# A change to a kernel

A Trainium2 kernel in Tile. Each change is traced through the code before it is run; then its result is given, and at the end why.

## The inputs

From the reference program:

~~~python
kernel_name = 'mk_macaron_d4_jaxref_r8_46a4c3'
~~~

The reference program's inputs, by name, type and shape:

~~~text
L0_attn_x: float32 [2, 1024, 128]
L0_attn_log_A: float32 [128]
L0_attn_B_w: float32 [128, 128]
L0_attn_B_b: float32 [128]
L0_attn_C_w: float32 [128, 128]
L0_attn_C_b: float32 [128]
L0_ffn_cn_w1: float32 [128, 128]
L0_ffn_cn_b1: float32 [128]
L0_ffn_cn_w2: float32 [128, 64]
L0_ffn_cn_b2: float32 [64]
L0_ffn_cn_w3: float32 [64, 32]
L0_ffn_cn_b3: float32 [32]
L0_ffn_cn_w4: float32 [32, 1]
L0_ffn_cn_b4: float32 [1]
L0_ffn_gc_w1: float32 [128, 64]
L0_ffn_gc_b1: float32 [64]
L0_ffn_gc_w2: float32 [64, 32]
L0_ffn_gc_b2: float32 [32]
L0_ffn_gc_w3: float32 [32, 1]
L0_ffn_gc_b3: float32 [1]
L0_ffn_adaptive_range: float32 [1]
L1_attn_Wq: float32 [128, 128]
L1_attn_bq: float32 [128]
L1_attn_Wk: float32 [128, 128]
L1_attn_bk: float32 [128]
L1_attn_Wv: float32 [128, 128]
L1_attn_bv: float32 [128]
L1_attn_Wo: float32 [128, 128]
L1_attn_bo: float32 [128]
L1_ffn_router_w: float32 [128, 8]
L1_ffn_up_w: float32 [7, 128, 512]
L1_ffn_gate_w: float32 [7, 128, 512]
L1_ffn_down_w: float32 [7, 512, 128]
L1_ffn_shared_up_w: float32 [128, 512]
L1_ffn_shared_gate_w: float32 [128, 512]
L1_ffn_shared_down_w: float32 [512, 128]
L2_attn_norm_w: float32 [128]
L2_attn_norm_b: float32 [128]
L2_attn_qkv_w: float32 [384, 128]
L2_attn_qkv_b: float32 [384]
L2_attn_proj_w: float32 [128, 128]
L2_attn_proj_b: float32 [128]
L2_ffn_w1_w: float32 [512, 128]
L2_ffn_w1_s: float32 [512]
L2_ffn_w2_w: float32 [512, 128]
L2_ffn_w2_s: float32 [512]
L2_ffn_h1_w: float32 [512, 512]
L2_ffn_h1_s: float32 [512]
L2_ffn_h2_w: float32 [512, 512]
L2_ffn_h2_s: float32 [512]
L2_ffn_w3_w: float32 [128, 512]
L2_ffn_w3_s: float32 [128]
L3_attn_norm1_w: float32 [128]
L3_attn_norm2_w: float32 [128]
L3_attn_g_wq: float32 [128, 128]
L3_attn_g_kv_down: float32 [128, 32]
L3_attn_g_k_up: float32 [32, 32]
L3_attn_g_v_up: float32 [32, 32]
L3_attn_g_wo: float32 [128, 128]
L3_attn_l_wq: float32 [128, 128]
L3_attn_l_wk: float32 [128, 32]
L3_attn_l_wv: float32 [128, 32]
L3_attn_l_wo: float32 [128, 128]
L3_ffn_Wg: float32 [128, 32]
L3_ffn_W1: float32 [32, 128, 64]
L3_ffn_W2: float32 [32, 64, 128]
L3_ffn_W3: float32 [32, 128, 64]
L3_ffn_Ws1: float32 [128, 128]
L3_ffn_Ws2: float32 [128, 128]
L3_ffn_Ws3: float32 [128, 128]
~~~

## The kernel

This version passes the check below. Parts that the changes do not touch are left out, as marked.

~~~python
from contextlib import ExitStack
import numpy as np
import concourse.bass as bass
import concourse.tile as tile
from concourse import bass_utils, mybir
from concourse.bass import ds, ts
F32 = mybir.dt.float32
F32R = mybir.dt.float32r
BF16 = mybir.dt.bfloat16
I32 = mybir.dt.int32
AF = mybir.ActivationFunctionType
ALU = mybir.AluOpType
# ... lines 13 to 15 left out
T = 2048
NT = 16
D = 128
CH = 4
LN_EPS = 1e-5
NB = 22
# ... lines 22 to 27 stand in the diff
    def add(self, name, a):
        a = np.asarray(a)
        if a.ndim == 1:
            a = a[:, None]
        self.at[name] = (self.n, a.shape[0], a.shape[1])
        self.parts.append(a)
        self.n += a.shape[1]
    def array(self):
        out = np.zeros((128, self.n), np.float32)
        for (o, r, c), a in zip(self.at.values(), self.parts):
            out[:r, o : o + c] = a
        return out
def rep(v, rows=128):
    return np.ascontiguousarray(np.broadcast_to(np.asarray(v).reshape(1, -1), (rows, np.asarray(v).size)))
def host_layout(i):
# ... lines 43 to 74 left out
    packs["pa"] = a
# ... lines 76 to 105 left out
    e.add("nb", f["L2_attn_norm_b"])
    e.add("wqk", f["L2_attn_qkv_w"][:256].T)
    e.add("bqk", rep(f["L2_attn_qkv_b"][:256]))
# ... lines 109 to 133 left out
    n.add("go", f["L3_attn_g_wo"])
    n.add("lqkv", np.concatenate([f["L3_attn_l_wq"][:, hq], f["L3_attn_l_wk"][:, hk], f["L3_attn_l_wv"]], axis=1))
    n.add("lo", f["L3_attn_l_wo"])
    for key, base in (("grope", 1000000.0), ("lrope", 10000.0)):
# ... lines 138 to 141 left out
        n.add(key, cs.reshape(8, 128, 16).transpose(1, 0, 2).reshape(128, 128))
# ... lines 143 to 147 left out
    def hid(w):
# ... lines 149 to 153 left out
    extra = {"ident": np.eye(128, dtype=np.float32), "l1up": cols(up), "l1gate": cols(gate), "l1down": hid(down)}
    extra["l2w"] = np.concatenate(
        [f["L2_ffn_w1_w"].T, f["L2_ffn_w2_w"].T]
        + [hid(np.ascontiguousarray(f[f"L2_ffn_{n}_w"].T)) for n in ("h1", "h2", "w3")],
        axis=1,
    )
    def pairs(w):
        return w.reshape(16, 2, 128, 64).transpose(2, 0, 3, 1).reshape(128, 2048)
    w1, w3 = pairs(f["L3_ffn_W1"]), pairs(f["L3_ffn_W3"])
    w2 = f["L3_ffn_W2"].reshape(16, 2, 64, 128).transpose(2, 1, 0, 3).reshape(128, 2048)
    parts = [w[:, 512 * g : 512 * g + 512] for g in range(4) for w in (w1, w3, w2)]
    extra["l3w"] = np.concatenate(parts + [f["L3_ffn_Ws1"], f["L3_ffn_Ws3"], f["L3_ffn_Ws2"]], axis=1)
    arrays = {n: p.array() for n, p in packs.items()}
# ... lines 167 to 172 stand in the diff
        self.const = self.pool("const", 1)
        self.st = self.pool("st", 4)
        self.lnp = self.pool("lnp", 1)
        self.uid = 0
        self.pool_copy = False
        self.side = self.l1cx = self.l2cx = self.l3cx = self.nacx = self.hl = self.akcx = None
        self.work, self.rest = "left", "right"
    def mark(self, label):
        pass
    def tp(self, name, bufs, **k):
        if k.get("space") is not DRAM:
# ... lines 184 to 187 left out
    def psum(self, shape=(128, 512), dt=F32, tag="ps", bufs=None):
        self.uid += 1
        bufs = self.ps_bufs if bufs is None else bufs
        return self.ps.tile(list(shape), dt, name=f"{tag}_{self.uid}", tag=tag, bufs=bufs)
    def t(self, pool, tag, shape, dt=F32, bufs=None):
        self.uid += 1
        k = {} if bufs is None else {"bufs": bufs}
        return pool.tile(list(shape), dt, name=f"{tag}_{self.uid}", tag=tag, **k)
    def load_pack(self, pool, name, engines=None):
# ... lines 197 to 199 left out
        def get(key):
            o, r, c = self.at[name][key]
            return tl[:r, o : o + c]
        return get
    def setup(self):
        nc = self.nc
        self.X = self.const.tile([128, NT, D], F32, name="X")
        xv = self.ins["x"].rearrange("(t p) d -> p t d", p=128)
        for c in range(CH):
            nc.scalar.dma_start(self.X[:, 4 * c : 4 * c + 4, :], xv[:, 4 * c : 4 * c + 4, :])
        self.ident = self.const.tile([128, 128], F32, name="ident")
        nc.sync.dma_start(self.ident, self.ins["ident"])
    def finish(self):
        ov = self.out.rearrange("(t p) d -> p t d", p=128)
        for c in range(CH):
            self.nc.sync.dma_start(ov[:, 4 * c : 4 * c + 4, :], self.X[:, 4 * c : 4 * c + 4, :])
    def rsqrt_steps(self, v, n, eps, mul=1.0):
        V = self.nc.vector
# ... lines 218 to 240 left out
    def all(self, steps):
        while True:
            try:
                next(steps)
# ... lines 245 to 248 left out
    def ln_steps(self, x, n, out):
        V = self.nc.vector
        st = self.t(self.st, "ln_st", [128, n, 6])
        mv = self.t(self.st, "ln_mv", [128, n, 2])
        for i in range(n):
            yield "V", 202, 0
            V.bn_stats(st[:, i, :], x[:, i, :])
        for i in range(n):
            yield "V", 75, 0
            V.bn_aggr(mv[:, i, :], st[:, i, :])
        r = yield from self.rsqrt_steps(mv[:, :, 1], n, LN_EPS)
        for i in range(n):
            yield "V", 256, 0
            V.tensor_scalar(out[:, i, :], x[:, i, :], mv[:, i, 0:1], r[:, i : i + 1], ALU.subtract, ALU.mult)
    def ln_tok(self, *a):
        self.all(self.ln_steps(*a))
    def timed(self, *streams, spare=()):
        free, now = {}, 0
        live = [[0, next(s, self), s, 0] for s in streams] + [[0, ("P", 0), s, 0] for s in spare]
        while True:
# ... lines 269 to 274 left out
            live = [r for r in live if r[1] is not self]
            if all(r[2] in spare for r in live):
                return
            at, _, i = min((max(r[0], free.get(r[1][0], 0)), r[3], i) for i, r in enumerate(live) if r[1] is not None)
            r = live[i]
            eng, took = r[1][:2]
# ... lines 281 to 290 left out
    def ln_T(self, c):
        y = self.t(self.lnp, "ln_y", [128, 4, D])
        self.ln_tok(self.X[:, 4 * c : 4 * c + 4, :], 4, y)
        return self.transposes(y, 4)
    def l0_prep(self, c):
        nc = self.nc
        A = self.A = self.load_pack(c, "pa")
# ... lines 298 to 305 left out
        sg = c.tile([128, 1], F32, name="l0_sg")
# ... lines 307 to 313 left out
    def l0_turned(self, P, b, k, engine="A", sums=None):
        c = 2 * b + k
        ln = self.t(P, f"ln{c}", [128, 4, D])
# ... lines 317 to 321 left out
        self.nc.scalar.activation(y, p, AF.Copy, accum_out=sums)
        return y
    def l0_ffn(self, P, b, k, sh):
        nc, A = self.nc, self.A
        mm = nc.tensor.matmul
        V, S = nc.vector, nc.scalar
# ... lines 328 to 335 left out
        for cyc in range(3):
            sw = tile("S", [128, 512])
# ... lines 338 to 345 left out
            if cyc == 0 and k == 1:
# ... lines 347 to 354 left out
                g1 = self.t(self.st, "l0_g1", [64, 1])
# ... lines 356 to 396 left out
            base = tile("ln", [128, 4, D]).rearrange("p t d -> p (t d)")
# ... lines 398 to 406 left out
        xs = self.X[:, 4 * c : 4 * c + 4, :].rearrange("p n f -> p (n f)")
        yield "V", 600
        V.scalar_tensor_tensor(xs, p, 0.5, xs, ALU.mult, ALU.add)
    def l0_attn(self, P, b, k, sh):
        nc, A = self.nc, self.A
        mm = nc.tensor.matmul
        c = 2 * b + k
        y = yield from self.l0_turned(P, b, k)
        xs = self.X[:, 4 * c : 4 * c + 4, :]
# ... lines 416 to 432 left out
        xs = xs.rearrange("p n f -> p (n f)")
        yield "V", 600
        nc.vector.tensor_tensor(xs, xs, q, ALU.add)
    def l0(self):
# ... lines 437 to 441 left out
        with self.tp("l0w", 1) as W, self.tp("l0", 1) as P:
# ... lines 443 to 452 left out
            def loads():
                for _ in pre:
                    yield "D", 5000
            E = mybir.EngineType
            with self.tc.manual_schedule(engines={E.PE, E.Activation, E.DVE}):
                self.timed(loads(), *(chunk(b, k) for b in range(2) for k in range(2)))
    def tick(self):
        if self.side is not None and next(self.side, self) is self:
            self.side = None
    def rush(self):
        while self.side is not None:
            self.tick()
# ... lines 465 to 468 left out
    def split(self, hi, lo, src, hi_eng, lo_eng):
        if hi_eng is self.nc.scalar:
            hi_eng.copy(hi, src)
        else:
            hi_eng.tensor_copy(hi, src)
        lo_eng.tensor_tensor(lo, src, hi.bitcast(F32), ALU.subtract)
    def mm3(self, out, wh, wl, xh, xl, start=True, stop=True):
        mm = self.nc.tensor.matmul
        mm(out, wh, xh, start=start, stop=False)
        mm(out, wh, xl, start=False, stop=False)
        mm(out, wl, xh, start=False, stop=stop)
# ... lines 480 to 482 left out
        P = self.l1cx.enter_context(self.tp("l1w", 1, side=side))
# ... lines 484 to 509 left out
        P = self.l1cx.enter_context(self.tp("l1w2", 1, side=side))
# ... lines 511 to 521 left out
    def l1_heads(self, side, keep=2):
        P = self.l1hP = self.l1cx.enter_context(self.tp("l1h", 1, side=side))
        self.lgs = P.tile([128, NT, 8], F32, name="lgs")
        self.hl, self.l1keep = {}, keep
    def l1_head(self, c, tiles=None):
        nc, P = self.nc, self.l1hP
        y, yt = tiles or (self.t(P, "y", [128, 4, D], bufs=1), self.t(P, "yt", [128, 512], bufs=1))
# ... lines 529 to 534 left out
        Q = P if c < self.l1keep else self.l1aP
        yh = Q.tile([128, 512], F32R, name=f"yh{c}")
        yl = Q.tile([128, 512], F32R, name=f"yl{c}")
# ... lines 538 to 547 left out
        self.hl[c] = yh, yl
    def l1_ffn(self, then=None):
        nc = self.nc
        mm = nc.tensor.matmul
        V = nc.vector
# ... lines 553 to 561 left out
        with ExitStack() as cx:
# ... lines 563 to 613 left out
                nb = P1.tile([128, 8], F32, name="nb")
                yield "V", 200
                V.tensor_reduce(nb, cmp, AX.X, ALU.add)
                end = P1.tile([128, 8], F32, name="end")
# ... lines 618 to 688 left out
                src = P1.tile([128, NB], I32, name="src")
# ... lines 690 to 697 left out
                be = P1.tile([1, NB, 7], F32, name="be")
# ... lines 699 to 783 left out
            def turn(j, r, h):
                hp = self.transposes(h, 4)
                ht = self.t(P, "ht", [128, 512])
                nc.scalar.copy(ht, hp)
                return j, r, ht
# ... lines 789 to 807 left out
            def loads():
                for _ in ups:
                    yield "D", 3000
            heads = [self.l1_head(c) for c in range(CH) if c not in hl]
            self.timed(loads(), *heads, route(), spare=(every,))
            got, hid, ready = [fetch(0), fetch(1)], [], []
# ... lines 814 to 850 left out
        P = self.akcx.enter_context(self.tp("ak", 1, side="right"))
# ... lines 852 to 856 left out
    def l1_attn(self):
        nc = self.nc
        mm = nc.tensor.matmul
        V, S = nc.vector, nc.scalar
        S1, S2, AV, PT, LAG = 3, 3, 1, 9, 116
        self.pool_copy = False
        with ExitStack() as cx:
# ... lines 864 to 879 left out
            sg = P1.tile([128, 8, 2, 4, 32], F32, name="stg")
# ... lines 881 to 887 left out
            def qkv(b):
                qk = self.t(P, "qk", [128, 8, 256])
                qks[b] = qk
                vp = vps[b]
                for c in range(2):
                    yp = self.ln_T(2 * b + c)
# ... lines 894 to 922 left out
            def prep(u, parts=1):
                b, g = u // 4, u % 4
                kp = kpads[u % 2]
                src = qks[b].rearrange("p t (w h d) -> p t w h d", w=2, d=8)[:, :, :, 4 * g : 4 * g + 4, :]
# ... lines 927 to 979 left out
            def pass2(u):
# ... lines 981 to 984 left out
                for a in range(2):
                    av = self.psum(tag="av", bufs=AV)
                    end = 512 * a + 512
# ... lines 988 to 1035 left out
            first = (n for u in range(8) for n in pass1(u))
# ... lines 1037 to 1039 left out
            ahead, last, done = (v for it in (q0, p0) for v in it), 0, 0
            while at2 < 8 * 144:
                if at1 < 8 * 144 and at1 - at2 < (30 if at2 < 40 else LAG):
                    u, at = at1 // 144, at1 % 144
                    if at1 == 40 or (at == 0 and u):
                        self.weave(ahead)
                        ahead, last, done = (prep(u + 1) if u < 7 else iter(())), at1, 0
# ... lines 1047 to 1050 left out
                    elif at1 - last >= (10 if done < 6 else 6) and (done < 6 or at > LAG + 8):
                        last = at1
# ... lines 1053 to 1071 left out
        V = self.nc.vector
# ... lines 1073 to 1084 left out
    def proj_tok(self, P, o, t0, w, bias=None, X=None):
# ... lines 1086 to 1088 left out
        nc.scalar.copy(oT, p)
        xs = (self.X if X is None else X)[:, t0 : t0 + 4, :]
        if bias is not None:
            nc.gpsimd.tensor_tensor(xs, xs, bias.unsqueeze(1).to_broadcast([128, 4, 128]), ALU.add)
# ... lines 1093 to 1095 left out
        xf = xs.rearrange("p n f -> p (n f)")
        nc.vector.tensor_tensor(xf, xf, q, ALU.add)
    def feat_out(self, P, yT, c, X=None):
        p = self.transposes(yT.rearrange("p (n f) -> p n f", f=128), 4)
        xs = (self.X if X is None else X)[:, 4 * c : 4 * c + 4, :].rearrange("p n f -> p (n f)")
        self.nc.vector.tensor_tensor(xs, xs, p, ALU.add)
    def l2_first(self, side):
        nc = self.nc
        self.l2cx = ExitStack()
        P = self.l2cx.enter_context(self.tp("l2w", 1, side=side))
        self.H = self.load_pack(P, "ph")
        self.E = self.load_pack(P, "pe")
        s3 = P.tile([128, 1], F32, name="l2s3")
        nc.gpsimd.tensor_scalar(s3, self.H("w3s"), 0.5, None, ALU.mult)
        self.l2s3 = s3
        self.w2 = P.tile([128, 5632], F32R, name="l2W")
        self.ne2 = P.tile([128, 11], F32, name="l2ne")
        self.lossy = P.tile([1, 1], I32, name="l2lossy")
        def steps():
            for i in range(11):
# ... lines 1116 to 1118 left out
                nc.scalar.copy(h, t)
                nc.vector.tensor_tensor(t, t, h.bitcast(F32), ALU.not_equal)
                nc.vector.tensor_reduce(self.ne2[:, i : i + 1], t, AX.X, ALU.max)
                yield
            m = P.tile([128, 1], F32, name="l2m")
            nc.vector.tensor_reduce(m, self.ne2, AX.X, ALU.max)
            p = self.psum()
            nc.tensor.transpose(p[0:1, 0:128], m, self.ident)
            n = P.tile([1, 1], F32, name="l2n")
            nc.vector.tensor_reduce(n, p[0:1, 0:128], AX.X, ALU.max)
            nc.vector.tensor_copy(self.lossy, n)
            yield
        return steps()
    def l2(self):
# ... lines 1133 to 1138 left out
        lossy = nc.values_load(
            self.lossy[0:1, 0:1], min_val=0, max_val=1, skip_runtime_bounds_check_because="the maximum of zeros and ones"
        )
        with self.tc.If(lossy == 0) as cmp:
# ... lines 1143 to 1147 left out
    def l2_arm(self, lossy):
        nc = self.nc
        V, S = nc.vector, nc.scalar
        H = self.H
        with ExitStack() as cx:
            WH, WL = self.w2, None
            if lossy:
                PW = cx.enter_context(self.tp("l2w2", 1, side="right"))
                WL = PW.tile([128, 5632], F32R, name="l2WL")
                for o in range(0, 5632, 512):
                    w = slice(o, o + 512)
                    t = self.t(PW, "t", [128, 512], bufs=2)
                    nc.sync.dma_start(t, self.ins["l2w"][:, w])
# ... lines 1161 to 1251 stand in the diff
        mm = nc.tensor.matmul
        def ps():
            return self.psum(tag="pa", bufs=2)
        hT = self.t(P, "hT", [128, 1024], bufs=1)
        sp = self.psum(tag="sp", bufs=1)
        for c in range(2):
# ... lines 1258 to 1317 stand in the diff
        P = self.l3P = self.l3cx.enter_context(self.tp("l3w", 1, side=side))
        self.M = self.load_pack(P, "pm")
        ltf = P.tile([128, 128], F32, name="ltf")
        nc.gpsimd.memset(ltf, 1.0)
        nc.gpsimd.affine_select(
# ... lines 1323 to 1331 left out
        self.gD = [dp.tile([32, 512], F32, name=f"gates{c}") for c in range(CH)]
        self.routed, self.w3 = {}, {}
# ... lines 1334 to 1337 left out
    def l3_steps(self, P, g):
        nc = self.nc
        H, L, n = self.w3[g]
        for o in range(0, 3 * n, 512):
            w = min(512, 3 * n - o)
            t = self.t(P, "ld", [128, 512], bufs=3)
            nc.sync.dma_start(t[:, :w], self.ins["l3w"][:, 1536 * g + o : 1536 * g + o + w])
            lo = nc.vector if o // 512 % 2 else nc.gpsimd
            self.split(H[:, o : o + w], L[:, o : o + w], t[:, :w], nc.scalar, lo)
            yield
    def l3_room(self, c):
        self.routed[c] = [self.t(self.l3P, f"y{x}", [128, 512], F32R, bufs=2) for x in "hl"]
    def l3_route(self, c, ps, P=None):
        nc, M, P = self.nc, self.M, P or self.l3P
        V, S = nc.vector, nc.scalar
# ... lines 1353 to 1367 stand in the diff
        l3 = lg[:, 0:128].rearrange("p (t e) -> p t e", e=32)
        def sm(tag, shape=(128, 4, 32), dt=F32):
            return self.t(P, tag, list(shape), dt, bufs=1)
# ... lines 1371 to 1420 stand in the diff
    def l3_ffn(self, then=iter(())):
        nc = self.nc
        V, S = nc.vector, nc.scalar
        mm = nc.tensor.matmul
        if not self.l3cx:
            self.l3_first("left")
            self.weave(self.l3_steps(self.l3P, 0))
        with ExitStack() as cx:
            PW = cx.enter_context(self.tp("l3w2", 1, side="left"))
            P = cx.enter_context(self.tp("l3b", 2, side="right"))
            for g in range(1, 5):
                self.l3_room3(PW, g)
            self.side = (v for g in range(1, 5) for v in self.l3_steps(PW, g))
            def weights(e, k):
                H, L, n = self.w3[e // 4]
                w = slice(n * k + 128 * (e % 4), n * k + 128 * (e % 4) + 128)
                return H[:, w], L[:, w]
            acc = {}
            gates = {}
            def gate(n):
                c, e = divmod(n, 17)
                if c < CH and e < 16:
# ... lines 1443 to 1445 left out
            def hidden(c, e):
                yh, yl = self.routed[c]
                h1 = self.psum(tag="h13", bufs=4)
                self.mm3(h1, *weights(e, 0), yh, yl)
                h3 = self.psum(tag="h13", bufs=4)
                self.mm3(h3, *weights(e, 1), yh, yl)
                sg = self.t(P, "sg", [128, 512], bufs=3)
                S.activation(sg, h1, AF.Silu)
                h = self.t(P, "h", [128, 512], bufs=3)
                if e < 16:
                    V.tensor_tensor(sg, sg, gates.pop(17 * c + e), ALU.mult)
                V.tensor_tensor(h, sg, h3, ALU.mult)
                hh = self.t(P, "hh", [128, 512], F32R, bufs=3)
                hl = self.t(P, "hl", [128, 512], F32R, bufs=3)
                self.split(hh, hl, h, S, nc.gpsimd)
                return c, e, hh, hl
            def result(c, e, hh, hl):
                if e == 0:
                    acc[c] = self.psum(tag="acc", bufs=1)
                self.mm3(acc[c], *weights(e, 2), hh, hl, start=(e == 0), stop=(e == 16))
                if e == 16:
                    yT = self.t(P, "yT", [128, 512], bufs=1)
                    S.activation(yT, acc[c], AF.Copy, scale=0.5)
# ... lines 1469 to 1475 stand in the diff
                gate(n)
            lag = []
            for c in range(CH):
                ahead = route(c + 1) if c + 1 < CH and c + 1 not in self.routed else iter(())
                for e in range(17):
                    lag.append(hidden(c, e))
                    gate(17 * c + e + GATES - 1)
                    if len(lag) > 2:
                        result(*lag.pop(0))
                    if e > 2:
                        next(ahead, None)
                    if e % 3 and 17 * c + e > 20:
                        next(then, None)
                    self.tick()
                for _ in ahead:
# ... lines 1491 to 1493 left out
            for _ in then:
# ... lines 1495 to 1497 left out
    def l3_attn_first(self, side):
        nc = self.nc
        V = nc.vector
        self.nacx = ExitStack()
        P = self.naP = self.nacx.enter_context(self.tp("na0", 1, side=side))
        N = self.N = self.load_pack(P, "pn")
        self.sg = P.tile([128, 4, 5, 4, 32], F32, name="sg")
        nc.gpsimd.memset(self.sg, 0.0)
        self.nb = [self.l3_batch(P, 0)]
# ... lines 1507 to 1514 left out
    def l3_batch(self, P, b):
        nc = self.nc
        R = P.tile([128, 8, D], F32, name=f"R{b}")
# ... lines 1518 to 1523 left out
    def l3_heads(self, n, b):
        nc, N, P, sg = self.nc, self.N, self.naP, self.sg
        V, S = nc.vector, nc.scalar
        mm = nc.tensor.matmul
        rope = N("lrope" if n else "grope").rearrange("p (t w d) -> p t w d", t=8, w=2)
        R, kp, vp, qs = self.nb[b]
        def tile(tag, shape):
            return self.t(P, tag, shape, bufs=1)
        for c in range(2):
            r4 = R[:, 4 * c : 4 * c + 4, :]
            if n == 0:
                self.ln_tok(self.X[:, 8 * b + 4 * c : 8 * b + 4 * c + 4, :], 4, r4)
# ... lines 1536 to 1546 left out
            a = tile("a", [128, 4, D])
            V.tensor_tensor(a, r4, rs.unsqueeze(2).to_broadcast([128, 4, D]), ALU.mult)
            yield
            yp = self.transposes(a, 4)
            y = tile("y", [128, 512])
            S.copy(y, yp)
            qk = tile("qk", [128, 4, 160])
            yield
            for i in range(4):
# ... lines 1556 to 1558 left out
                S.copy(vp[:, ti, 0:36].rearrange("p (h d) -> p h d", d=9)[:, :, 0:8], p[:, 160:192].rearrange("p (h d) -> p h d", d=8))
# ... lines 1560 to 1600 left out
    def l3_attn(self):
        nc = self.nc
        V, S = nc.vector, nc.scalar
        mm = nc.tensor.matmul
# ... lines 1605 to 1608 left out
        N = self.N
        with ExitStack() as cx:
# ... lines 1611 to 1626 left out
            def out(n, b, g, av, a):
                ot = ots[n, b]
                self.attn_half(P, av, ot[:, 4 * a : 4 * a + 4], g, V if n == 0 else S)
                if g == 3:
                    R = self.nb[b][0]
                    self.proj_tok(P, ot[:, 4 * a : 4 * a + 4, :], 4 * a, N("lo" if n else "go"), X=R)
                    if n:
                        t0 = 8 * b + 4 * a
                        xs = self.X[:, t0 : t0 + 4, :]
# ... lines 1636 to 1639 left out
            def whole(b, g):
                if g == 0:
                    ots[0, b] = self.t(P, "ot", [128, 8, 128])
                _, kp, _, qs = self.nb[b]
                for a in range(2):
                    av = self.psum(tag="av", bufs=AV)
                    end = 512 * a + 512
                    for kc in range(4 * a + 3, -1, -1):
                        n = min(end - 128 * kc, 512)
                        w = max(n, 256)
                        pts = []
                        for j in range(4):
                            p = self.psum(tag="s2", bufs=S2)
                            mm(p[:, 0:w], kp[:, g, 128 * kc : 128 * kc + 128], qs[:, j, end - w : end], start=True, stop=True)
                            pt = self.t(P, "pt", [128, 512], bufs=10)
                            S.activation(pt[:, 0:n], p[:, w - n : w], AF.Exp, scale=sc)
# ... lines 1656 to 1665 left out
                            pts.append(pt)
# ... lines 1667 to 1669 left out
                        owed.append(
# ... lines 1671 to 1674 left out
                    owed.append(lambda av=av, a=a: out(0, b, g, av, a))
            def near(b, g):
                if g == 0:
                    ots[1, b] = self.t(P, "ot", [128, 8, 128])
                _, kp, _, qs = self.nb[b]
                avs = {}
                for kc in range(7, -1, -1):
# ... lines 1682 to 1687 left out
                    for jj in range(2):
# ... lines 1689 to 1698 left out
                        S.activation(half, p.rearrange("p (w q) -> p w q", w=2)[:, :, o : o + n], AF.Exp, scale=sc)
# ... lines 1700 to 1706 left out
                    for a in (1, 0):
                        lo, hi = max(q0, 512 * a), min(512 * a + 512, q0 + n)
                        if lo < hi:
                            owed.append(
# ... lines 1711 to 1714 left out
                        if kc == 3 * a:
                            owed.append(lambda av=avs[a], a=a: out(1, b, g, av, a))
            def beside(main, it, every):
                for k, _ in enumerate(main):
                    if k % every == every - 1:
                        next(it, None)
                    self.tick()
                for _ in it:
                    pass
            S2, AV, KEEP = 4, 2, 2
            beside((v for g in range(4) for v in whole(0, g)), self.l3_heads(0, 1), 7)
            settle()
            beside((v for g in range(4) for v in whole(1, g)), self.l3_heads(1, 0), 7)
            settle()
            beside((v for g in range(4) for v in near(0, g)), self.l3_heads(1, 1), 2)
# ... lines 1730 to 1736 stand in the diff
        self.nacx.close()
        self.nacx = None
STAGES = ["l0", "l1_ffn", "l1_attn", "l1_ffn2", "l2", "l3_ffn1", "l3_attn", "l3_ffn"]
def build(tc, ins, out, at, stages=None):
    with ExitStack() as ctx:
        net = Net(tc, ctx, ins, out, at)
        net.setup()
        for s in STAGES if stages is None else stages:
            with net.tp("ps", 1, space=PSUM) as net.ps:
                net.ps_bufs = {"l1_attn": 1, "l2": 5, "l3_ffn": 3, "l3_ffn1": 3, "l3_attn": 2}.get(s, 8)
# ... lines 1747 to 1751 left out
def kernel(**inputs):
    import concourse.bacc as bacc
    from concourse.bass_utils import run_bass_kernel_spmd
    arrays, at = host_layout(inputs)
# ... lines 1756 to 1761 left out
    out = nc.dram_tensor("out_0_dram", (T, D), F32, kind="ExternalOutput").ap()
    with tile.TileContext(nc) as tc:
        build(tc, ins, out, at)
    r = run_bass_kernel_spmd(nc, [feeds], core_ids=[0])
    return r.results[0]["out_0_dram"].reshape(np.asarray(inputs["L0_attn_x"]).shape)
~~~

## The check

Each version is built for the chip and then run in the instruction-level simulator with its race detector on. The run must end, and the outputs must be finite and agree with the reference within bounds. A version can fail by a data race, a semaphore race, a deadlock, NaN or inf, wrong values, a read of memory that it has not written, or a refusal by the build. The simulator fills memory that was never written with NaN and refuses most reads of bytes that still belong to an earlier tile. Tile gives a tile its slot at its first write; tiles of one tag take their slots in the order in which the code first writes them, while other ready work may be reordered; a deadlock over slots is found when the kernel is built.

## Change 1, to the kernel above

~~~diff
--- before.py
+++ after.py
@@ -22,6 +22,7 @@
 LATENCY = 127
 START = 7700, 7700, 11700, 13700
 GATES = 4
+PAIRS = 14
 class Pack:
     def __init__(self):
         self.at, self.parts, self.n = {}, [], 0
@@ -167,6 +168,76 @@
     arrays.update(extra)
     arrays["x"] = f["L0_attn_x"].reshape(T, D)
     return arrays, {n: p.at for n, p in packs.items()}
+class Step:
+    def __init__(self, prio, after, eng=None, ns=0, fn=None, gen=None, take=(), give=()):
+        self.prio, self.after = prio, [a for a in after if a is not None]
+        self.eng, self.ns, self.fn, self.gen, self.take, self.give = eng, ns, fn, gen, take, give
+        self.at = self.end = None
+class Plan:
+    def __init__(self):
+        self.steps, self.prio = [], 0
+    def ring(self, size):
+        return {"size": size, "taken": []}
+    def buffer(self, ring):
+        return {"ring": ring, "readers": 0, "free": None}
+    def add(self, eng, ns, fn, after=(), take=(), give=(), prio=None):
+        for g in give:
+            g["readers"] += 1
+        self.steps.append(Step(self.prio if prio is None else prio, after, eng, ns, fn, None, take, give))
+        return self.steps[-1]
+    def chain(self, gen, after=(), prio=None):
+        self.steps.append(Step(self.prio if prio is None else prio, after, gen=gen))
+        return self.steps[-1]
+    def ready(self, s):
+        if s.at is None:
+            if any(a.end is None for a in s.after):
+                return None
+            s.at = max((a.end + LATENCY for a in s.after), default=0)
+            if s.gen:
+                self.go(s)
+        t = s.at
+        for g in s.take:
+            size, taken = g["ring"]["size"], g["ring"]["taken"]
+            if len(taken) >= size:
+                old = taken[len(taken) - size]["free"]
+                if old is None:
+                    return None
+                t = max(t, old)
+        return t
+    def go(self, s):
+        for n in s.gen:
+            if n is not None:
+                s.eng, s.ns = n[:2]
+                return
+        s.end = s.at
+    def run(self):
+        free = {}
+        while self.steps:
+            best = None
+            for s in self.steps:
+                t = self.ready(s)
+                if t is not None:
+                    key = max(t, free.get(s.eng, 0)), s.prio
+                    if best is None or key < best[0]:
+                        best = key, s
+            assert best is not None, "no step can be taken"
+            (t, _), s = best
+            if s.end is None:
+                end = free[s.eng] = t + s.ns
+                for g in s.take:
+                    g["ring"]["taken"].append(g)
+                if s.gen:
+                    s.at = end + LATENCY
+                    self.go(s)
+                else:
+                    s.fn()
+                    s.end = end
+                for g in s.give:
+                    g["readers"] -= 1
+                    if not g["readers"]:
+                        g["free"] = end
+            if s.end is not None:
+                self.steps.remove(s)
 class Net:
     def __init__(self, tc, ctx, ins, out, at):
         self.tc, self.nc, self.ctx, self.ins, self.out, self.at = tc, tc.nc, ctx, ins, out, at
@@ -1161,91 +1232,141 @@
                     nc.gpsimd.tensor_tensor(WL[:, w], t, WH[:, w].bitcast(F32), ALU.subtract)
             P = cx.enter_context(self.tp("l2b", 2 - lossy, side="left"))
             PA = cx.enter_context(self.tp("l2c", 2 - lossy, side="left"))
-            self.side = self.l3_steps(self.l3P, 0)
-            def hl(src):
-                h = self.t(P, "hh", [128, 512], F32R, bufs=10 - lossy)
-                l = self.t(P, "hl", [128, 512], F32R, bufs=10 - lossy)
-                self.split(h, l, src, V, V)
-                return h, l
-            def part(o, xs, off, stride, ks, n):
-                mm = nc.tensor.matmul
-                for k in ks:
-                    w = slice(off + k * stride, off + k * stride + 128)
-                    xh, xl = xs[k]
-                    mm(o, WH[:, w], xh, start=(k == 0), stop=False)
+            plan = Plan()
+            banks = plan.ring(self.ps_bufs)
+            pairs, fs, sgs = plan.ring(PAIRS - 5 * lossy), plan.ring(3), plan.ring(3)
+            mm = nc.tensor.matmul
+            def bank():
+                return plan.buffer(banks)
+            def take(g):
+                g["tile"] = self.psum()
+                return g["tile"]
+            def pair():
+                return plan.buffer(pairs)
+            def take_pair(g):
+                h, l = (self.t(P, f"h{x}", [128, 512], F32R, bufs=PAIRS - 5 * lossy) for x in "hl")
+                g["tile"] = h, l
+                return h
+            part_ns = 640 if lossy else 427
+            def part(g, x, w, first, last, after, **k):
+                def fn():
+                    o = take(g) if first else g["tile"]
+                    xh, xl = x["tile"]
+                    mm(o, WH[:, w], xh, start=first, stop=False)
                     if lossy:
                         mm(o, WL[:, w], xh, start=False, stop=False)
-                    mm(o, WH[:, w], xl, start=False, stop=(k == n - 1))
-            hid = {}
-            def first(m):
-                yp = self.ln_T(m % CH)
-                y = self.t(P, "y", [128, 512])
-                S.copy(y, yp)
-                xs = [hl(y)]
-                hid[m] = []
+                    mm(o, WH[:, w], xl, start=False, stop=last)
+                return plan.add("P", part_ns, fn, after, take=[g] if first else [], give=[x], **k)
+            def cut(x, f, src, after, give):
+                def fn():
+                    h, l = x["tile"]
+                    V.tensor_tensor(l, src(), h.bitcast(F32), ALU.subtract)
+                return plan.add("V", 600, fn, after, give=give)
+            def col(w):
+                return slice(w, w + 128)
+            def first(m, after):
+                c, ln = m % CH, [None]
+                def norm():
+                    ln[0] = self.t(self.lnp, "ln_y", [128, 4, D])
+                    yield from self.ln_steps(self.X[:, 4 * c : 4 * c + 4, :], 4, ln[0])
+                n = plan.chain(norm(), after)
+                g, x = bank(), pair()
+                def turn():
+                    p = take(g)
+                    for i in range(4):
+                        nc.tensor.transpose(p[:, 128 * i : 128 * i + 128], ln[0][:, i, :], self.ident)
+                n = plan.add("P", 430, turn, [n], take=[g])
+                n = plan.add("A", 570, lambda: S.copy(take_pair(x), g["tile"]), [n], take=[x])
+                n = cut(x, None, lambda: g["tile"], [n], [g])
+                out = []
                 for o in range(4):
-                    g = self.psum()
-                    part(g, xs, 128 * o, 0, (0,), 1)
-                    u = self.psum()
-                    part(u, xs, 512 + 128 * o, 0, (0,), 1)
-                    sg = self.t(P, "sg", [128, 512])
-                    S.activation(sg, g, AF.Silu, scale=H("w1s")[:, o : o + 1])
-                    f = self.t(P, "f", [128, 512], bufs=3)
-                    V.scalar_tensor_tensor(f, u, H("w2s")[:, o : o + 1], sg, ALU.mult, ALU.mult)
-                    hid[m].append(hl(f))
-                    yield
-            def middle(m, nm, off):
-                hs, ns = hid[m], []
-                def end(g, o):
-                    f = self.t(P, "f", [128, 512], bufs=3)
-                    S.activation(f, g, AF.Gelu, scale=H(nm)[:, o : o + 1])
-                    ns.append(hl(f))
-                g0, g1 = self.psum(), self.psum()
-                for o, g in enumerate((g0, g1)):
-                    part(g, hs, off + 128 * o, 512, range(3), 4)
-                    yield
-                for o, g in enumerate((g0, g1)):
-                    part(g, hs, off + 128 * o, 512, (3,), 4)
-                    end(g, o)
-                for o in (2, 3):
-                    g = self.psum()
-                    part(g, hs, off + 128 * o, 512, range(4), 4)
-                    end(g, o)
-                    yield
-                hid[m] = ns
-            def last(m):
-                g = self.psum()
-                part(g, hid[m], 5120, 128, range(4), 4)
-                yo = self.t(P, "yo", [128, 512])
-                S.activation(yo, g, AF.Copy, scale=self.l2s3)
-                yield
-                self.feat_out(P, yo, m % CH)
-                yield
-            def ffns():
-                yield from first(0)
-                for m in range(2 * CH):
-                    yield from middle(m, "h1s", 1024)
-                    yield from middle(m, "h2s", 3072)
-                    if m + 1 < 2 * CH:
-                        yield from first(m + 1)
-                    yield from last(m)
+                    plan.prio += 1
+                    a, b = bank(), bank()
+                    na = part(a, x, col(128 * o), True, True, [n])
+                    nb = part(b, x, col(512 + 128 * o), True, True, [n])
+                    sg, f, y = plan.buffer(sgs), plan.buffer(fs), pair()
+                    def silu(sg=sg, a=a, o=o):
+                        sg["tile"] = self.t(P, "sg", [128, 512], bufs=3)
+                        S.activation(sg["tile"], a["tile"], AF.Tanh, scale=s1[:, o : o + 1])
+                    def gated(sg=sg, a=a):
+                        V.scalar_tensor_tensor(sg["tile"], sg["tile"], 1.0, a["tile"], ALU.add, ALU.mult)
+                    def product(sg=sg, b=b, f=f, o=o):
+                        f["tile"] = self.t(P, "f", [128, 512], bufs=3)
+                        V.scalar_tensor_tensor(f["tile"], b["tile"], s12[:, o : o + 1], sg["tile"], ALU.mult, ALU.mult)
+                    na = plan.add("A", 570, silu, [na], take=[sg])
+                    na = plan.add("V", 660, gated, [na], give=[a])
+                    na = plan.add("V", 660, product, [na, nb], take=[f], give=[b, sg])
+                    na = plan.add("A", 570, lambda y=y, f=f: S.copy(take_pair(y), f["tile"]), [na], take=[y])
+                    out.append((y, cut(y, f, lambda f=f: f["tile"], [na], [f])))
+                return out
+            def middle(hs, nm, off):
+                out = []
+                for o in range(4):
+                    plan.prio += 1
+                    g, n = bank(), None
+                    for k, (x, after) in enumerate(hs):
+                        n = part(g, x, col(off + 128 * o + 512 * k), k == 0, k == 3, [n, after])
+                    f, y = plan.buffer(fs), pair()
+                    def gelu(y=y, g=g, o=o):
+                        S.activation(take_pair(y), g["tile"], AF.Gelu, scale=H(nm)[:, o : o + 1])
+                    def again(f=f, g=g, o=o):
+                        f["tile"] = self.t(P, "f", [128, 512], bufs=3)
+                        S.activation(f["tile"], g["tile"], AF.Gelu, scale=H(nm)[:, o : o + 1])
+                    a = plan.add("A", 570, gelu, [n], take=[y], give=[g])
+                    a = plan.add("A", 570, again, [n, a], take=[f], give=[g])
+                    out.append((y, cut(y, f, lambda f=f: f["tile"], [a], [f])))
+                return out
+            def last(m, hs):
+                g, q, n = bank(), bank(), None
+                plan.prio += 1
+                for k, (x, after) in enumerate(hs):
+                    n = part(g, x, col(5120 + 128 * k), k == 0, k == 3, [n, after])
+                yo = [None]
+                def scaled():
+                    yo[0] = self.t(P, "yo", [128, 512])
+                    S.activation(yo[0], g["tile"], AF.Copy, scale=self.l2s3)
+                def turn():
+                    p = take(q)
+                    for i in range(4):
+                        nc.tensor.transpose(p[:, 128 * i : 128 * i + 128], yo[0][:, 128 * i : 128 * i + 128], self.ident)
+                def add():
+                    c = m % CH
+                    xs = self.X[:, 4 * c : 4 * c + 4, :].rearrange("p n f -> p (n f)")
+                    V.tensor_tensor(xs, xs, q["tile"], ALU.add)
+                n = plan.add("A", 570, scaled, [n], give=[g])
+                n = plan.add("P", 430, turn, [n], take=[q])
+                return plan.add("V", 600, add, [n], give=[q])
+            s1 = self.t(P, "s1", [128, 4])
+            V.tensor_scalar(s1, H("w1s"), 0.5, None, ALU.mult)
+            s12 = self.t(P, "s12", [128, 4])
+            V.tensor_tensor(s12, s1, H("w2s"), ALU.mult)
             def pa():
                 return self.psum(tag="pa", bufs=2)
-            others = {
-                32: self.l2_attn(PA, 0),
-                60: self.l2_attn(PA, 1),
-                74: self.l3_route(0, pa, PA),
-                90: self.l3_route(1, pa, PA),
-            }
-            live = []
-            for n, _ in enumerate(ffns()):
-                if n in others:
-                    live.append(others[n])
-                while live and next(live[0], self) is self:
-                    live.pop(0)
-                self.tick()
-            assert not live
-            self.rush()
+            def loads():
+                for _ in self.l3_steps(self.l3P, 0):
+                    yield "A", 570
+            plan.chain(loads(), prio=1000)
+            ended, attn, route, hs = {}, {}, None, {}
+            for m in range(2 * CH):
+                for k in (m, m + 1):
+                    if k in hs or k == 2 * CH:
+                        continue
+                    plan.prio = 100 * m + (25 if k > m else 0)
+                    hs[k] = first(k, [attn[k // 2 - 2] if k >= CH else None])
+                plan.prio = 100 * m + 20
+                x = middle(hs[m], "h1s", 1024)
+                plan.prio += 10
+                x = middle(x, "h2s", 3072)
+                plan.prio += 10
+                n = last(m, x)
+                if m < CH and m % 2:
+                    attn[m // 2] = plan.chain(self.l2_attn(PA, m // 2), [n, prev], prio=100 * m + 250)
+                if CH <= m < CH + 2:
+                    route = plan.chain(self.l3_route(m - CH, pa, PA), [n, route, attn[1]], prio=100 * m + 350)
+                prev = n
+            E = mybir.EngineType
+            with self.tc.manual_schedule(engines={E.PE, E.Activation, E.DVE}):
+                plan.run()
     def l2_attn(self, P, b):
         nc, E = self.nc, self.E
         V, S = nc.vector, nc.scalar
@@ -1258,60 +1379,72 @@
             t0 = 8 * b + 4 * c
             xs = self.X[:, t0 : t0 + 4, :]
             u = self.t(P, "u", [128, 4, D])
-            self.ln_tok(xs, 4, u)
-            yield
+            yield from self.ln_steps(xs, 4, u)
             w = self.t(P, "w", [128, 4, D])
-            self.ln_tok(u, 4, w)
+            yield from self.ln_steps(u, 4, w)
             nc.gpsimd.tensor_tensor(xs, xs, u, ALU.add)
-            yield
+            yield "P", 430
             p = ps()
             for i in range(4):
                 nc.tensor.transpose(p[:, i * 128 : i * 128 + 128], w[:, i, :], self.ident)
+            yield "V", 600
             V.tensor_scalar(hT[:, 512 * c : 512 * c + 512], p, E("nw"), E("nb"), ALU.mult, ALU.add)
-            yield
-            for i in range(4):
-                p = ps()
-                mm(p[:, 0:256], hT[:, 512 * c + 128 * i : 512 * c + 128 * i + 128], E("wqk"), start=True, stop=True)
-                qk = self.t(P, "qk", [128, 256], bufs=3)
-                V.tensor_tensor(qk, p[:, 0:256], E("bqk"), ALU.add)
-                if i % 2:
-                    yield
-                n = 4 * c + i
-                mm(sp[:, 0:128], qk[:, 0:128], qk[:, 128:256], start=(n == 0), stop=(n == 7))
-        yield
+            qk = {}
+            for i in range(5):
+                if i < 4:
+                    yield "P", 427, 0
+                    p = ps()
+                    mm(p[:, 0:256], hT[:, 512 * c + 128 * i : 512 * c + 128 * i + 128], E("wqk"), start=True, stop=True)
+                if i > 0:
+                    yield "P", 214, 0
+                    n = 4 * c + i - 1
+                    mm(sp[:, 0:128], qk[i - 1][:, 0:128], qk[i - 1][:, 128:256], start=(n == 0), stop=(n == 7))
+                if i < 4:
+                    yield "V", 330
+                    qk[i] = self.t(P, "qk", [128, 256], bufs=3)
+                    V.tensor_tensor(qk[i], p[:, 0:256], E("bqk"), ALU.add)
         mx = self.t(self.st, "l2mx", [128, 1])
+        yield "V", 200
         V.tensor_reduce(mx, sp[:, 0:128], AX.X, ALU.max)
         nm = self.t(self.st, "l2nm", [128, 1])
+        yield "V", 75
         V.tensor_scalar(nm, mx, -1.0 / 32, None, ALU.mult)
         ex = self.t(P, "ex", [128, 128])
         sm = self.t(self.st, "l2sm", [128, 1])
+        yield "A", 250
         S.activation(ex, sp[:, 0:128], AF.Exp, bias=nm, scale=1.0 / 32, accum_out=sm)
+        yield "V", 75
         V.reciprocal(sm, sm)
+        yield "V", 200
         V.tensor_scalar(ex, ex, sm, None, ALU.mult)
-        yield
+        yield "P", 214
         p = ps()
         mm(p[:, 0:128], ex, E("wp"), start=True, stop=True)
         G = self.t(P, "G", [128, 128])
+        yield "V", 200
         V.tensor_copy(G, p[:, 0:128])
-        yield
+        yield "P", 214
         p = ps()
         mm(p[:, 0:128], E("wv"), G, start=True, stop=True)
         W = self.t(P, "W", [128, 128])
+        yield "V", 200
         V.tensor_copy(W, p[:, 0:128])
+        yield "P", 214
         p = ps()
         mm(p[:, 0:128], E("bv"), G, start=True, stop=True)
         bb = self.t(P, "bb", [128, 128])
+        yield "V", 200
         V.tensor_tensor(bb, p[:, 0:128], E("bp"), ALU.add)
-        yield
         for c in range(2):
             xs = self.X[:, 8 * b + 4 * c : 8 * b + 4 * c + 4, :]
             nc.gpsimd.tensor_tensor(xs, xs, bb.unsqueeze(1).to_broadcast([128, 4, 128]), ALU.add)
+            yield "P", 860
             q = ps()
             for i in range(4):
                 mm(q[:, 128 * i : 128 * i + 128], hT[:, 512 * c + 128 * i : 512 * c + 128 * i + 128], W, start=True, stop=True)
             xf = xs.rearrange("p n f -> p (n f)")
+            yield "V", 600
             V.tensor_tensor(xf, xf, q, ALU.add)
-            yield
     def l3_first(self, side):
         nc = self.nc
         self.l3cx = ExitStack()
@@ -1353,15 +1486,22 @@
         mm = nc.tensor.matmul
         cnt = self.cnt
         yt = self.t(P, "yt", [128, 4, D], bufs=1)
-        self.ln_tok(self.X[:, 4 * c : 4 * c + 4, :], 4, yt)
-        yield
+        yield from self.ln_steps(self.X[:, 4 * c : 4 * c + 4, :], 4, yt)
+        yield None
+        yield "P", 430
         p = ps()
         for i in range(4):
             nc.tensor.transpose(p[:, i * 128 : i * 128 + 128], yt[:, i, :], self.ident)
+        yield "A", 570
         y = self.t(P, "y", [128, 512], bufs=1)
         S.copy(y, p)
-        self.split(*self.routed[c], y, V, V)
-        yield
+        yield "V", 330
+        yh, yl = self.routed[c]
+        V.tensor_copy(yh, y)
+        yield "V", 600
+        V.tensor_tensor(yl, y, yh.bitcast(F32), ALU.subtract)
+        yield None
+        yield "P", 220
         lg = ps()
         for i in range(4):
             mm(lg[:, 32 * i : 32 * i + 32], y[:, 128 * i : 128 * i + 128], M("wg"), start=True, stop=True)
@@ -1371,50 +1511,70 @@
         def bc(a):
             return a.unsqueeze(2).to_broadcast([128, 4, 32])
         mx = sm("mx", (128, 4))
+        yield "V", 200
         V.tensor_reduce(mx, l3, AX.X, ALU.max)
         pr = sm("pr")
+        yield "V", 200
         V.tensor_tensor(pr, l3, bc(mx), ALU.subtract)
+        yield "A", 250
         S.activation(pr, pr, AF.Exp)
-        yield
+        yield None
         sums = sm("sums", (128, 4))
+        yield "V", 200
         V.tensor_reduce(sums, pr, AX.X, ALU.add)
+        yield "V", 75
         V.reciprocal(sums, sums)
+        yield "V", 200
         V.tensor_tensor(pr, pr, bc(sums), ALU.mult)
         top = sm("top", (128, 4, 8))
+        yield "V", 400
         for i in range(4):
             V.max(top[:, i, :], pr[:, i, :])
-        yield
+        yield None
         gt, eq, inc = sm("gt"), sm("eq"), sm("inc")
         v4 = top[:, :, 3:4].to_broadcast([128, 4, 32])
+        yield "V", 200
         V.tensor_tensor(gt, pr, v4, ALU.is_gt)
+        yield "V", 200
         V.tensor_tensor(eq, pr, v4, ALU.is_equal)
         cg = sm("cg", (128, 4))
+        yield "V", 200
         V.tensor_reduce(cg, gt, AX.X, ALU.add)
+        yield "V", 330
         V.tensor_tensor_scan(
             inc.rearrange("p t e -> p (t e)"), M("seg"), eq.rearrange("p t e -> p (t e)"), 0.0, ALU.mult, ALU.add
         )
-        yield
+        yield None
+        yield "V", 200
         V.tensor_tensor(inc, inc, bc(cg), ALU.add)
+        yield "V", 200
         V.scalar_tensor_tensor(eq, inc, 4.0, eq, ALU.is_le, ALU.mult)
         mk = sm("mk", dt=BF16)
+        yield "V", 200
         V.tensor_tensor(mk, gt, eq, ALU.add)
+        yield "V", 400
         for i in range(4):
             n = 4 * c + i
             V.tensor_tensor(cnt[:, n + 1, :], cnt[:, n, :], mk[:, i, :], ALU.add)
-        yield
+        yield None
+        yield "P", 110
         rk = ps()
         mm(rk[:, 0:128], self.lt3, mk.rearrange("p t e -> p (t e)"), start=True, stop=False)
         mm(rk[:, 0:128], self.on3, cnt[:, 4 * c : 4 * c + 4, :].rearrange("p t e -> p (t e)"), start=False, stop=True)
+        yield "V", 200
         V.tensor_tensor(pr, pr, mk, ALU.mult)
+        yield "V", 200
         V.scalar_tensor_tensor(pr, rk[:, 0:128].rearrange("p (t e) -> p t e", e=32), 1024.0, pr, ALU.is_lt, ALU.mult)
-        yield
+        yield None
+        yield "P", 430
         wp = ps()
         for i in range(4):
             nc.tensor.transpose(wp[:32, 128 * i : 128 * i + 128], pr[:, i, :], self.ident)
         wT = self.t(P, "wT", [32, 512], bufs=1)
+        yield "V", 330
         V.tensor_copy(wT, wp[:32, :])
         nc.sync.dma_start(self.gD[c], wT)
-        yield
+        yield None
     def l3_ffn1(self):
         self.l3_attn_first("right")
         self.l3_ffn(self.l3_heads(0, 0))
@@ -1469,7 +1629,7 @@
                     self.feat_out(P, yT, c)
             def route(c):
                 self.l3_room(c)
-                return self.l3_route(c, self.psum)
+                return (v for v in self.l3_route(c, self.psum) if v is None)
             if 0 not in self.routed:
                 self.weave(route(0))
             for n in range(GATES - 1):
@@ -1730,7 +1890,7 @@
             settle()
             for c in range(2):
                 self.l3_room(c)
-            routes = (v for c in range(2) for v in self.l3_route(c, self.psum))
+            routes = (v for c in range(2) for v in self.l3_route(c, self.psum) if v is None)
             beside((v for g in range(4) for v in near(1, g)), routes, 3)
             settle()
             self.rush()
~~~

### Trace

1. The hunks, in order.
 - `PAIRS = 14` is new.
 - `Step` and `Plan` are a host-side list scheduler. It picks the step with the least `(start, prio)` and calls its function, so it fixes the order in which instructions are written.
 - `l2_arm`: the FFN generators become plan steps over four rings: PSUM banks (`self.ps_bufs` = 5), `hh`/`hl` pairs (14, or 9 when lossy), and `f` and `sg` (3 each). `ln_y` comes from `self.lnp`. Silu becomes Tanh with `s1` and `s12`. All of it runs inside `manual_schedule` for PE, Activation and DVE.
 - `l2_attn` and `l3_route` yield engine and time before each operation, and the order of `qk` and `sp` is altered.
 - `l3_ffn` and `l3_attn` filter the route generator to its `None` yields.

2. Arithmetic of the gate. Silu(w1s·a)·w2s·b equals 0.5·w1s·a·(tanh(0.5·w1s·a)+1)·w2s·b. The code has `s1` = 0.5·w1s, then `(sg + 1) * a`, then `b * s12 * sg` with s12 = s1·w2s. These agree. Each `V.scalar_tensor_tensor` has one PSUM tensor input (`a` in `gated`, `b` in `product`), so the one-PSUM-tensor-input limit in the Trainium skill's PSUM page is kept.

3. PSUM budget: 5 banks of tag `ps`, 2 of `pa` and 1 of `sp` make 8. Each `pa` tile in `l2_attn` is evacuated by the V step before the next `ps()`. `part` starts its group with `start=first` and each group owns a bank, so no group clears another's bits.

4. Names. `prev` is read only at odd m, after the assignment at m=0. `attn[k // 2 - 2]` for k=4 is read at m=3 and was set at m=1; for k=6 it is read at m=5 and was set at m=3. `route` begins as None and is filtered. The late reads of X are therefore ordered after the attention that writes it.

5. Buffers outside the rings are the next question. `norm()` does `ln[0] = self.t(self.lnp, "ln_y", [128, 4, D])`. That call gives no `bufs`, and `self.lnp = self.pool("lnp", 1)`, so tag `ln_y` has one slot. No `plan.ring` guards it: `n = plan.chain(norm(), after)` has neither take nor give. Does anything keep `norm` of first(1) behind the transposes of first(0)?

6. The `after` lists: `hs[k] = first(k, [attn[k // 2 - 2] if k >= CH else None])`. For k = 0, 1, 2, 3 this is `[None]`, which `Step` filters to an empty list. All four norms are ready at time 0, with prio 0, 25, 125 and 225. On the first scan `ready` sets `s.at = 0` and `go` runs each up to its first yield, `("V", 202)`. The four `ln_y` tiles are created there, but no slot is taken yet, since the first write comes only in the last loop of `ln_steps`.

7. `run` by hand.
 - Norm0 has key (0, 0) and is taken: end 202, next `at` = 202 + 127 = 329.
 - The loads chain at (0, 1000) on A goes next; it does not use V as its booked engine.
 - Norm0 is now (329, 0), norm1 (202, 25), norm2 (202, 125). Norm1 is taken: end 404, next `at` 531.
 - Norm0 is (404, 0) because 329 < 404, and beats norm2 at (404, 125). It is taken: end 606, next `at` 733.
 - Norm1 is (606, 25): end 808, next 935. Norm0 is then (808, 0).
 So norm0 and norm1 alternate. The 127 of `LATENCY` makes the just-run chain unready when V comes free, and the other chain starts earlier despite its worse prio.

8. A middle stretch: the `("V", 75, 0)` steps. A chain that ends at t is next ready at t+127, so after norm0 and norm1 take 75 each there is still a hole of 52, into which norm2 may come. This makes the mixing greater. The `rsqrt_steps` body is left out, but both chains run the same one, with norm1 about one step behind. Nothing printed makes norm1 lag by a whole chain.

9. The last stretch: four `("V", 256, 0)` steps, each followed by `V.tensor_scalar(out[:, i, :], ...)`. Norm0 at i=0 ends at t and is next ready at t+127; norm1 runs its step in the meantime, and 256 > 127 keeps the alternation. With norm1 one or two steps behind, the order on V is: ln_y0[0], a step of norm1, ln_y0[1], ln_y1[0], ln_y0[2], and so on. The turn of first(0) is added with `after=[n]`. It becomes ready only after norm0's chain ends, plus two latencies, and so is written later still. The first write of ln_y1 thus precedes both the last writes of ln_y0 and the PE transposes that read ln_y0.

10. Consequence. The single slot belongs to ln_y0 from its first write until all its accessors are done. The first write of ln_y1 must await that release. But ln_y0[2], ln_y0[3] stand behind it on DVE, whose order is fixed by `manual_schedule(engines={E.PE, E.Activation, E.DVE})`, and the PE transposes need those writes. The release waits for DVE instructions queued behind the waiter: a cycle. The old code called `ln_T`, which wrote LN and transposes together, so tiles of `ln_y` never overlapped.

11. A second place, briefly: the pair ring. With four firsts open, each wants one x pair and four output pairs, 20 against 14 in all, before `middle` takes its own. Parts of later firsts are chosen whenever PE would idle, so pairs may be filled by first(1) to first(3) while `middle` of m=0 waits to take its `y`. That would end at `"no step can be taken"`. Whether greedy timing gets there is not settled by hand; it is the same class of failure in substance.

12. A third: `hT` and `sp` have one buffer each, and `attn[1]` follows last(3) and last(2) but not `attn[0]`, whose prio 350 is worse than all of m=3 (up to 349). Overlap is possible there, again a slot cycle, though less certain.

13. Weighing. The `ln_y` overlap follows from the printed constants at the very start of the plan, in either arm, and is met while the kernel is built. Data ordering and values look sound otherwise. The forecast is a slot deadlock on `ln_y`, found by the build.

Verdict before the run: it deadlocks (chance of passing: 6 in 100).

### Result

The version deadlocked.

~~~text
DeadlockException: Deadlock detected!
Tile ln_y_2609_9306 (needed by I-9382, InstTensorScalarPtr from kernel.py::333) is waiting for a slot of tag 'ln_y' of pool 'lnp' (bufs=1); all of that tag's slots are held by ln_y_2606_9303.
If the tiles on a line above must be live at the same time, raise bufs= for their tag or give some of them another tag.
  line 1923, in kernel: with tile.TileContext(nc) as tc:
~~~

## Trying a fix

Steps 5 to 10 found this: `ln_y_2609` waits at `InstTensorScalarPtr` for the single `ln_y` slot held by `ln_y_2606`. The uid gap of three fits two adjacent norms. The repair must order each norm behind the previous `turn`, and close steps 11 and 12 too.

~~~diff
--- before.py
+++ after.py
@@ -1265,10 +1265,10 @@
             def col(w):
                 return slice(w, w + 128)
-            def first(m, after):
+            def first(m, after, held):
                 c, ln = m % CH, [None]
                 def norm():
                     ln[0] = self.t(self.lnp, "ln_y", [128, 4, D])
                     yield from self.ln_steps(self.X[:, 4 * c : 4 * c + 4, :], 4, ln[0])
-                n = plan.chain(norm(), after)
+                n = plan.chain(norm(), after + [turned.get(m - 1)])
                 g, x = bank(), pair()
                 def turn():
@@ -1276,5 +1276,5 @@
                     for i in range(4):
                         nc.tensor.transpose(p[:, 128 * i : 128 * i + 128], ln[0][:, i, :], self.ident)
-                n = plan.add("P", 430, turn, [n], take=[g])
+                n = turned[m] = plan.add("P", 430, turn, [n, *held], take=[g])
                 n = plan.add("A", 570, lambda: S.copy(take_pair(x), g["tile"]), [n], take=[x])
                 n = cut(x, None, lambda: g["tile"], [n], [g])
@@ -1347,19 +1347,20 @@
                     yield "A", 570
             plan.chain(loads(), prio=1000)
-            ended, attn, route, hs = {}, {}, None, {}
+            turned, attn, route, hs = {}, {}, None, {}
+            plan.prio = 0
+            hs[0] = first(0, [], [])
             for m in range(2 * CH):
-                for k in (m, m + 1):
-                    if k in hs or k == 2 * CH:
-                        continue
-                    plan.prio = 100 * m + (25 if k > m else 0)
-                    hs[k] = first(k, [attn[k // 2 - 2] if k >= CH else None])
                 plan.prio = 100 * m + 20
                 x = middle(hs[m], "h1s", 1024)
-                plan.prio += 10
+                k = m + 1
+                if k < 2 * CH:
+                    plan.prio = 100 * m + 25
+                    hs[k] = first(k, [attn[k // 2 - 2] if k >= CH else None], [n for _, n in x])
+                plan.prio = 100 * m + 34
                 x = middle(x, "h2s", 3072)
                 plan.prio += 10
                 n = last(m, x)
                 if m < CH and m % 2:
-                    attn[m // 2] = plan.chain(self.l2_attn(PA, m // 2), [n, prev], prio=100 * m + 250)
+                    attn[m // 2] = plan.chain(self.l2_attn(PA, m // 2), [n, prev, attn.get(m // 2 - 1)], prio=100 * m + 250)
                 if CH <= m < CH + 2:
                     route = plan.chain(self.l3_route(m - CH, pa, PA), [n, route, attn[1]], prio=100 * m + 350)
~~~

A norm now starts only after the previous transposes are written, so one `ln_y` slot suffices. Holding each `turn` until the `h1s` pairs of the block before are cut keeps eager firsts from filling 14 or 9 pairs, and `attn[1]` follows `attn[0]`, so `hT` and `sp` stay single. The tight place is the lossy arm, where nine pairs and five banks are reused in order; left-out lines may also hide a second fault. Chance of passing: 77 in 100.

The patched version passed the check.

The pass confirms that ordering the norms frees the single `ln_y` slot; the patched version was not run on a chip. "The repair must ... close steps 11 and 12 too" is too strong: the message names only `ln_y`. `held` and `attn.get(m // 2 - 1)` were not tested alone. The patch adds more order than the message asks for: `held` gives up running the next block's transposes and gate beside `h1s`.

## Why change 1 failed

The deciding rule is Tile's: a slot is held until all accessors of its tile are done. `manual_schedule` keeps DVE and PE in the written order, so a first write that stands before the old tile's last writes waits for work queued behind it. Before the change `ln_T` wrote each norm and its transposes together, which protected the one slot. The patch cures that cycle. That `manual_schedule` fixes the written order is read from its use here; its code is not printed.

On a chip. The build stops while the instructions are being ordered, so no program exists and nothing reaches a chip.

The trace in hindsight. The forecast before the run was right. Steps 5 to 10 decided it: one slot, empty `after` lists, alternation on V.

Steps 8 and 9 rested on the left-out body of `rsqrt_steps`; the message agrees with them.

Step 11's doubt very likely ends for the failing version: the error arises at the `with tile.TileContext(nc)` line and not at `"no step can be taken"`, so the plan ran through. The patched version keeps 14 and 9 pairs but starts each `turn` after the `h1s` cuts of the block before, so its pass says nothing of the pair ring without that order.

Step 12's overlap of `attn[0]` and `attn[1]` on `hT` and `sp` was not reported. The patched version excludes it through `attn.get(m // 2 - 1)`. Whether it would have failed alone was not run.

To carry over. When a change hands instruction order to a list scheduler, check each pool tag that no ring guards. On an engine kept in written order, a first write that waits for a slot must not stand before any access that the slot's release waits for, nor before work that such an access needs. Making that write depend on the last reader of the tile that holds the slot, here the transposes, is a sufficient way to ensure this.
